# A change to a kernel

A Trainium2 kernel in raw Bass. Each change is traced through the code before it is run; then its result is given, and at the end why.

## The inputs

From the reference program:

~~~python
kernel_name = 'mk_gnn_ffn_d1_gnn_r32_56d0f5'
~~~

The reference program's inputs, by name, type and shape:

~~~text
x: float32 [3125, 256]
src: int32 [53125]
dst: int32 [53125]
L0_gnn_W1a: float32 [256, 512]
L0_gnn_b1a: float32 [512]
L0_gnn_W1b: float32 [512, 512]
L0_gnn_b1b: float32 [512]
L0_gnn_W2a: float32 [512, 512]
L0_gnn_b2a: float32 [512]
L0_gnn_W2b: float32 [512, 256]
L0_gnn_b2b: float32 [256]
L0_gnn_eps1: float32 []
L0_gnn_eps2: float32 []
L0_ffn_Wg: float32 [256, 8]
L0_ffn_bg: float32 [8]
L0_ffn_W1: float32 [8, 256, 512]
L0_ffn_b1: float32 [8, 512]
L0_ffn_W2: float32 [8, 512, 256]
L0_ffn_b2: float32 [8, 256]
~~~

## The kernel

This version passes the check below. Parts that the changes do not touch are left out, as marked.

~~~python
from contextlib import ExitStack
import concourse.bass as bass
from concourse import mybir
F32 = mybir.dt.float32
F32R = mybir.dt.float32r
F16 = mybir.dt.float16
I32 = mybir.dt.int32
U8 = mybir.dt.uint8
ALU = mybir.AluOpType
ACT = mybir.ActivationFunctionType
AX_X = mybir.AxisListType.X
ds = bass.ds
P = 128
LN_EPS = 1e-5
DT = 16
NB = 8
IG = 7
TB = 4
SG = 5
BW = 4
UB = 3
XEARLY = 4
def gnn_moe_kernel(nc, x, src, dst, W1a, b1a, W1b, b1b, W2a, b2a, W2b, b2b, eps1, eps2,
                   Wg, bg, W1, b1, W2, b2, out):
    N, D = x.shape
    H = W1a.shape[1]
    E = Wg.shape[1]
    EDGES = src.shape[0]
    TILES = -(-N // P)
    FULL = N // P
    TAIL = N - FULL * P
    NP = TILES * P
    KD, KH = D // P, H // P
# ... lines 34 to 38 left out
    ATILES = NP // DT
    ITEMS = CHUNKS + ATILES - 1
    IGROUPS = -(-ITEMS // IG)
    ITEMS_PAD = IGROUPS * IG
    IPAD = -(-ITEMS_PAD // 8) * 8
    MC = TILES * DT
    SW = 2 * P
    STRIPS = -(-NP // SW)
    SLAST = NP - (STRIPS - 1) * SW
    BLKS = -(-TILES // BW)
    QG = TILES // SG
# ... lines 50 to 59 left out
    with ExitStack() as ctx:
        def sb(name, shape, dt=F32):
            return ctx.enter_context(nc.sbuf_tensor(name, shape, dt))
        def at(off, name, shape, dt=F32):
            off = -(-off // 32) * 32
            with ExitStack() as s_:
                if off:
                    s_.enter_context(nc.sbuf_tensor(f"{name}_below", [P, off], U8))
                return s_.enter_context(nc.sbuf_tensor(name, shape, dt))
        def S(name):
            return ctx.enter_context(nc.semaphore(name))
        a_d = nc.dram_tensor("a_d", [STRIPS, P, TILES, SW], F32).ap()
        g_d = nc.dram_tensor("g_d", [TILES, P, 2 * H], F32).ap()
        rows_d = nc.dram_tensor("rows_d", [(E * RB + 1) * P, RW], F32).ap()
        w2b = sb("w2b", [P, KH, D])
        b2b_all = sb("b2b_all", [P, D])
        wg = sb("wg", [P, KD, E])
        b1a_c = sb("b1a_c", [P, KH])
        b2a_c = sb("b2a_c", [P, KH])
        b1_c = sb("b1_c", [P, E, KH])
        b1b_c = sb("b1b_c", [P, KH])
        bg_all = sb("bg_all", [P, E])
        scale = sb("scale", [P, 2])
        ident = sb("ident", [P, P])
        ones = sb("ones", [P, P])
        before = sb("before", [P, P])
        expert_id = sb("expert_id", [P, BW, E])
        row_of = sb("row_of", [P, 1])
        region = sb("region", [P, E])
        block_row = sb("block_row", [P, BLOCKS])
        fill = sb("fill", [P, RW])
        stats = sb("stats", [P, TILES, 6])
        mv = sb("mv", [P, TILES, 2])
        ln = sb("ln", [P, 6, TILES])
        per_expert = sb("per_expert", [P, 5, E])
        blocks_i = sb("blocks_i", [P, E], I32)
        ends_i = sb("ends_i", [P, E], I32)
        turns = sb("turns", [P, 2])
        turns_i = sb("turns_i", [P, 1], I32)
        real = sb("real", [P, 1])
        block_expert = sb("block_expert", [P, BLOCKS])
        block_pos = sb("block_pos", [P, 2, BLOCKS])
        block_pos_i = sb("block_pos_i", [P, BLOCKS], I32)
        block_expert_i = sb("block_expert_i", [P, BLOCKS], I32)
        dest = sb("dest", [P, BLOCKS])
# ... lines 105 to 110 stand in the diff
        X2 = STRIP + 2 * TILES * SW * 4 + 18432
        SLOT = 2 * SG * SW * 4
        SLOTS = (X2 - 18432 - 2 * SLOT, X2 - 18432, X2 - 18432 - SLOT)
        assert TILES * 2 * H * 4 <= STRIP and STRIPS % 2 == 1 and 5 * CB * P * 4 <= SLOT and 2 * SLOT <= TILES * SW * 4
        o = 0
        pick_m = [at(o + h * IG * MC * 2, f"pick_m{h}", [P, IG, MC], F16) for h in range(TB)]
        pick_s = [at(o + h * IG * P * 2 + TB * IG * MC * 2, f"pick_s{h}", [P, IG, P], F16) for h in range(TB)]
# ... lines 118 to 124 left out
        begun = at(o, "begun", [P, CB, ATILES], F16)
        o += CB * ATILES * 2
# ... lines 127 to 130 left out
        o += MC * 2
        ones_h = at(o, "ones_h", [P, 2], F16)
        zero = at(o + 32, "zero", [P, 1])
        o += 64
        item_neg = at(o, "item_neg", [P, IPAD])
        o += IPAD * 4
        key_part = at(o, "key_part", [P, IPAD])
# ... lines 138 to 146 stand in the diff
                                      for k, n in enumerate(("edge_s", "edge_d", "e1", "e2", "e3")))
        o += 5 * CB * P * 4
        next_d = at(o, "next_d", [P, CB], I32)
        chunk_id = at(o + 32, "chunk_id", [P, CB])
        span_c = at(o + 64, "span_c", [P, 3, CB])
        o += 128
        item_row = at(o, "item_row", [P, IPAD])
# ... lines 154 to 156 left out
        assert o <= X2
        o = X2 + 20480
        table = at(o, "table", [P, IGROUPS, IG + 1], I32)
        o += IGROUPS * (IG + 1) * 4
        ends = at(o, "ends", [P, ATILES // 2], I32)
        o += ATILES * 2
        assert o <= X2 + TILES * D * 4
        strip = at(STRIP, "strip", [P, 2, TILES, SW], F32R)
        row_i = at(STRIP, "row_i", [P, IPAD], I32)
        row_ends = at(STRIP + IPAD * 4, "row_ends", [P, ATILES])
        xp_f = at(XPO, "xp_f", [P, TILES, 2, D])
        xp = at(XPO, "xp", [P, TILES, 2, D], F32R)
        w1a = at(X2, "w1a", [P, KD, H])
        w1b = at(X2 + KD * H * 4, "w1b", [P, KH, H])
        w2a = at(X2 + (KD + KH) * H * 4, "w2a", [P, KH, H])
        ring = [at(o, f"ring{k}", [P, 2, SG, SW], F32R) for k, o in enumerate(SLOTS)]
        aT = at(Z3, "aT", [P, KD, BW * P])
# ... lines 174 to 182 stand in the diff
        rows = at(Z3 + 8192, "rows", [P, 2, BW, RW])
        gT = at(Z3 + 16448, "gT", [P, BW, KD, P])
        o = Z3 + 20544
        parts = [at(o + k * TILES * E * 4, f"part{k}", [P, TILES, E]) for k in range(7)]
        gates, top, first, second, either, at_, total = parts
        top_i = at(o + 7 * TILES * E * 4, "top_i", [P, TILES, E], mybir.dt.uint32)
        o += 8 * TILES * E * 4
        upto = at(o, "upto", [P, TILES + 1, E])
        o += (TILES + 1) * E * 4
# ... lines 192 to 200 stand in the diff
        b2_all = at(65536, "b2_all", [P, E, D])
        o = 73728
        xb = at(o, "xb", [P, UB, RW])
        o += UB * RW * 4
        yb = at(o, "yb", [P, UB, D])
        o += UB * D * 4
        xbT = at(o, "xbT", [P, KD, P])
        o += KD * P * 4
        w_now = [at(o + u * KD * H * 4, f"w_now{u}", [P, KD, H]) for u in range(UB)]
        o += UB * KD * H * 4
        hbT = [at(o + u * KH * P * 4, f"hbT{u}", [P, KH, P]) for u in range(UB)]
        o += UB * KH * P * 4
        assert o <= STRIP
        psum = ctx.enter_context(nc.psum_tensor("psum", [P, 8 * 512], F32))
        bank = [psum[:, i * 512:(i + 1) * 512] for i in range(8)]
        NWEIGHTS = 13
        edges_in, pad_made, x_in, weights_in, consts = (
            S("edges_in"), S("pad_made"), S("x_in"), S("weights_in"), S("consts"))
        spans_made, cols_made, cols_read, counted, tables_made = (
            S("spans_made"), S("cols_made"), S("cols_read"), S("counted"), S("tables_made"))
        onehots, items_done, bank_free, evac = S("onehots"), S("items_done"), S("bank_free"), S("evac")
        strip_put = [S(f"strip_put{s}") for s in range(STRIPS)]
        stats_made, var_made, root_made, rstd_made, xn_made, xn_hi, xp_made = (
# ... lines 224 to 230 stand in the diff
        gp_in = [S(f"gp_in{q}") for q in range(QG)]
        xs_clear, xs_in, xs_biased = S("xs_clear"), S("xs_in"), S("xs_biased")
        a2T_out, w2b_done, x2_made, x2_var, x2_root, xn2_made, xn2_turned, xn2_out, gate_sum, gate_out = (
            S("a2T_out"), S("w2b_done"), S("x2_made"), S("x2_var"), S("x2_root"), S("xn2_made"), S("xn2_turned"),
            S("xn2_out"), S("gate_sum"), S("gate_out"))
        rows_id, picked, placed, slots_made, ends_made, blocks_made, fill_put = (
            S("rows_id"), S("picked"), S("placed"), S("slots_made"), S("ends_made"), S("blocks_made"), S("fill_put"))
        b2a_in, z_made, z_turned = S("b2a_in"), S("z_made"), S("z_turned")
        scattered = [S(f"scattered{k}") for k in range(2)]
        expert1_in, expert2_in, bias2_in = S("expert1_in"), S("expert2_in"), S("bias2_in")
        block_in = [S(f"block_in{u}") for u in range(UB)]
        bx_turned, bx_out, w_copied, bh, bg_out, by, by_out, dest_made = (
            S("bx_turned"), S("bx_out"), S("w_copied"), S("bh"), S("bg_out"), S("by"), S("by_out"), S("dest_made"))
        block_put = [S(f"block_put{u}") for u in range(UB)]
        out_put = S("out_put")
        dve, act_s, pool_s = S("dve"), S("act_s"), S("pool_s")
        CP = [P] * (CB - 1) + [CLAST]
        def twice(row):
            return row.rearrange("p (i a) -> p i a", a=1).to_broadcast([P, IPAD, 2])
        def tiles_of(b):
# ... lines 251 to 268 stand in the diff
            return QG if s < STRIPS - 2 else 1
        def strips_of(b):
            return range(2 * b, min(2 * b + 2, STRIPS))
        def staged_slot(t):
            return t - DIRECT if DIRECT <= t < FULL else None
        def fill_ends(engine, experts):
            engine.wait_ge(ends_made, 1)
            for e in experts:
                end = engine.value_load(ends_i[0:1, e:e + 1], min_val=e * RB * P, max_val=e * RB * P + N)
                engine.dma_start(rows_d[ds(end, P), :], fill[:, :]).then_inc(fill_put, 16)
# ... lines 279 to 283 left out
        def _(sp):
            C3 = (CB - 1) * P
            sp.wait_ge(pad_made, 3)
            for to, of in ((edge_d, dst), (edge_s, src)):
                sp.dma_start(to[:, 0:CB - 1, :], of[0:C3 * P].rearrange("(b p e) -> p b e", p=P, e=P)).then_inc(edges_in, 16)
                sp.dma_start(to[0:CLAST - 1, CB - 1, :], of[C3 * P:CFULL * P].rearrange("(p e) -> p e", e=P)).then_inc(edges_in, 16)
                sp.dma_start(to[CLAST - 1:CLAST, CB - 1, 0:CTAIL],
                             of[CFULL * P:EDGES].rearrange("(p e) -> p e", p=1)).then_inc(edges_in, 16)
# ... lines 292 to 294 left out
            with nc.allow_non_contiguous_dma(reason="biases as columns, one scalar for all partitions"):
                loads = [
                    (scale[:, 0:1], eps1.rearrange("(a b) -> a b", a=1).to_broadcast([P, 1])),
                    (scale[:, 1:2], eps2.rearrange("(a b) -> a b", a=1).to_broadcast([P, 1])),
# ... lines 299 to 307 left out
                    (b2b_all[:, :], b2b.rearrange("(a n) -> a n", a=1).to_broadcast([P, D])),
                    (bg_all[:, :], bg.rearrange("(a n) -> a n", a=1).to_broadcast([P, E])),
                ]
                assert len(loads) == NWEIGHTS
                for to, of in loads:
                    sp.dma_start(to, of).then_inc(weights_in, 16)
            sp.wait_ge(consts, 19)
            sp.dma_start(rows_d[E * RB * P:(E * RB + 1) * P, :], fill[:, :]).then_inc(fill_put, 16)
            def load_group(L, b, q):
                g = group_of(L, b, q)
                if g >= 3:
                    sp.wait_ge(ring_used, g - 2)
# ... lines 320 to 322 left out
                if width(b) == BW * P:
                    sp.dma_start(ring_of(g)[:, :, :, :].bitcast(F32),
                                 a_d[2 * b:2 * b + 2, :, q * SG:q * SG + SG, :].rearrange("u p s d -> p u s d")).then_inc(ring_in[g % 3], 16)
                else:
                    sp.dma_start(ring_of(g)[:, 0, :, 0:P].bitcast(F32), a_d[2 * b, :, q * SG:q * SG + SG, 0:P]).then_inc(ring_in[g % 3], 16)
            for s in range(STRIPS):
                w = SW if s < STRIPS - 1 else SLAST
                for q in range(parts_of(s)):
                    sp.wait_ge(evac, min((s + 1) * (SW // DT) + 2 * q, ATILES) // 2)
                    ts = slice(q * SG, q * SG + SG) if parts_of(s) > 1 else slice(0, TILES)
                    sp.dma_start(a_d[s, :, ts, 0:w], strip[:, s % 2, ts, 0:w].bitcast(F32)).then_inc(strip_put[s], 16)
# ... lines 334 to 339 left out
            def put_residual(b):
                sp.wait_ge(x2_made, b + 1)
                t0, n = b * BW, len(tiles_of(b))
                if n == BW:
# ... lines 344 to 346 left out
            for L in range(2):
                for b in range(BLKS):
                    for q in range(QG):
                        if group_of(L, b, q) >= 3:
                            load_group(L, b, q)
                        if L == 1 and 1 <= b < BLKS - 1 and q == QG - 1:
                            put_residual(b - 1)
                        if (L, b, q) == (1, 0, 2):
                            sp.wait_ge(ring_used, group_of(1, 0, 0))
                            for j in range(2):
                                sp.wait_ge(g_put[j], 16 * len([t for t in range(DIRECT, FULL) if (t - DIRECT) % 2 == j]))
                            for q_ in range(2, QG):
# ... lines 359 to 365 stand in the diff
                            sp.dma_start(xs[:, 0:FULL, :], x[0:FULL * P, :].rearrange("(t p) d -> p t d", p=P)).then_inc(xs_in, 16)
                            sp.dma_start(xs[0:TAIL, FULL, :], x[FULL * P:N, :]).then_inc(xs_in, 16)
            put_residual(BLKS - 2)
            sp.wait_ge(ring_used, group_of(1, BLKS - 1, 2))
            sp.dma_start(we1[:, :, :, :].rearrange("p e k n -> p (e k) n"),
                         W1.rearrange("e (k p) n -> p (e k) n", p=P)).then_inc(expert1_in, 16)
            sp.wait_ge(ring_used, group_of(1, BLKS - 1, 4))
            sp.dma_start(we2[:, :, :, :].rearrange("p e k n -> p (e k) n"),
                         W2.rearrange("e (k p) n -> p (e k) n", p=P)).then_inc(expert2_in, 16)
            sp.dma_start(b2_all[:, :, :].rearrange("p e d -> p (e d)"),
                         b2.rearrange("e d -> (e d)").rearrange("(a n) -> a n", a=1).to_broadcast([P, E * D])).then_inc(bias2_in, 16)
            put_residual(BLKS - 1)
# ... lines 378 to 387 left out
            for k in range(2):
                sp.wait_ge(scattered[k], 16 * 2 * sum(len(tiles_of(b)) for b in range(k, BLKS, 2)))
# ... lines 390 to 396 left out
        def _(pool):
# ... lines 398 to 402 left out
            pool.iota(chunk_id[:, :], [[P, CB]], base=0, channel_multiplier=1, **f32).then_inc(consts, 1)
            pool.iota(item_h[:, :], [[1, IPAD]], base=0, channel_multiplier=0, **f32).then_inc(consts, 1)
            pool.memset(ones_h[:, :], 1.0).then_inc(consts, 1)
            pool.memset(zero[:, :], 0.0).then_inc(consts, 1)
            pool.iota(item_neg[:, :], [[-512, IPAD]], base=0, channel_multiplier=0, **f32).then_inc(consts, 1)
            pool.iota(item_row[0:1, :], [[1, IPAD]], base=1, channel_multiplier=0, **f32).then_inc(consts, 1)
            pool.iota(col_h[:, :], [[1, MC]], base=0, channel_multiplier=0, **f32).then_inc(consts, 1)
            pool.memset(ones[:, :], 1.0).then_inc(consts, 1)
            pool.memset(ident[:, :], 0.0).then_inc(consts, 1)
            pool.iota(expert_id[:, :, :], [[0, BW], [1, E]], base=0, channel_multiplier=0, **f32).then_inc(consts, 1)
            pool.iota(block_row[:, :], [[P, BLOCKS]], base=0, channel_multiplier=0, **f32).then_inc(consts, 1)
            pool.iota(row_of[:, :], [[1, 1]], base=0, channel_multiplier=1, **f32).then_inc(consts, 1)
            pool.iota(region[:, :], [[RB * P, E]], base=0, channel_multiplier=0, **f32).then_inc(consts, 1)
            pool.memset(fill[:, 0:D], 0.0).then_inc(consts, 1)
            pool.iota(fill[:, D:D + 1], [[1, 1]], base=NP, channel_multiplier=1, **f32).then_inc(consts, 1)
            pool.iota(put_before[:, :, 0:1], [[16, BTURNS], [0, 1]], base=-16, channel_multiplier=0, **f32).then_inc(consts, 1)
            pool.iota(put_before[:, :, 1:UB], [[16, BTURNS], [0, UB - 1]], base=0, channel_multiplier=0, **f32).then_inc(consts, 1)
            pool.wait_ge(consts, 17)
            pool.affine_select(out=ident[:, :], in_=ident[:, :], compare_op=ALU.not_equal, fill=1.0,
# ... lines 422 to 441 stand in the diff
                pool.dma_start(g_d[t, :, :], g_st[:, j, :, :].rearrange("p k n -> p (k n)").bitcast(F32)).then_inc(g_put[j], 16)
            pool.wait_ge(down, TILES)
            pool.memset(xs[:, FULL, :], 0.0).then_inc(xs_clear, 1)
            pool.wait_ge(xs_in, 32)
            pool.tensor_tensor(xs[:, :, :], xs[:, :, :],
                               b2b_all[:, :].rearrange("p (t d) -> p t d", t=1).to_broadcast([P, TILES, D]),
                               ALU.add).then_inc(xs_biased, 1)
            for b in range(BLKS):
                k, n = b % 2, len(tiles_of(b))
                if b >= 2:
                    pool.wait_ge(scattered[k], 16 * 2 * BW * (b // 2))
                else:
                    pool.wait_ge(ring_used, group_of(1, 0, 0))
                pool.iota(rows[:, k, 0:n, D:D + 1], [[P, n], [0, 1]], base=b * BW * P, channel_multiplier=1, **f32).then_inc(rows_id, 1)
                pool.wait_ge(rows_id, b + 1)
                pool.wait_ge(slots_made, b + 1)
                for j, t in enumerate(tiles_of(b)):
# ... lines 459 to 463 left out
            pool.wait_ge(out_put, 16 * BLKS)
            def add_rows(u):
                pool.nop(nofuse=True)
                pool.indirect_dma_start(out[:, :], bass.IndirectOffsetOnAxis(dest_i[:, u:u + 1], 0), yb[:, u, :], None,
                                        bounds_check=N - 1, oob_is_err=False,
                                        compute_op=ALU.add).then_inc(block_put[u], 16)
# ... lines 470 to 488 left out
        def _(act):
# ... lines 490 to 505 left out
            def norm(t):
                act.activation(xp_f[:, t, 1, :], xp_f[:, t, 1, :], ACT.Identity,
                               bias=ln[:, 5, t:t + 1], scale=ln[:, 4, t:t + 1]).then_inc(xn_made, 1)
# ... lines 509 to 512 left out
            for p in range(ATILES // 2):
# ... lines 514 to 519 left out
                act.wait_ge(items_done, act.snap(end, min_val=1, max_val=ITEMS_PAD))
                act.copy(strip[:, s % 2, :, c * DT:(c + 2) * DT].rearrange("p s (t d) -> p t s d", t=2),
                         pair(p).rearrange("p t (s d) -> p t s d", d=DT)).then_inc(evac, 1)
                if p + NB // 2 < ATILES // 2:
                    act.wait_ge(evac, p + 1)
# ... lines 525 to 534 left out
            def take_sums(b):
                act.wait_ge(ring_used, group_of(0, b, QG))
                for f in range(KD):
                    act.copy(aT[:, f, 0:width(b)], bank[(b % 2) * KD + f][:, 0:width(b)]).then_inc(aT_out, 1)
            def relus(b, sem, to, bias, done):
                for m in range(KH):
                    act.wait_ge(sem, b * KH + m + 1)
                    act.activation(to[:, m, 0:width(b)], bank[4 + m][:, 0:width(b)], ACT.Relu, bias=bias[:, m:m + 1]).then_inc(done, 1)
            def round_g(b):
                for j, t in enumerate(tiles_of(b)):
                    act.wait_ge(down, t + 1)
                    n = staged_slot(t)
                    if n is None:
                        act.copy(gp[:, t, 0, :], bank[4 + j]).then_inc(g_hi, 1)
                    else:
                        if n >= 2:
                            act.wait_ge(g_put[n % 2], 16 * (n // 2))
                        act.copy(g_st[:, n % 2, 0, :], bank[4 + j]).then_inc(g_hi, 1)
# ... lines 553 to 560 left out
            def residual(b):
                act.wait_ge(ring_used, group_of(1, b, QG))
                if b:
                    act.wait_ge(w2b_done, b * BW)
# ... lines 565 to 571 left out
            def take_turned(b):
                n = len(tiles_of(b))
                act.wait_ge(xn2_turned, b + 1)
                for h in range(0, n, 2):
                    k = min(2, n - h)
                    act.copy(gT[:, h:h + k, :, :].rearrange("p j k n -> p (j k n)"),
                             bank[(b % 2) * 4 + 2 + h // 2][:, 0:k * D]).then_inc(xn2_out, 1)
# ... lines 579 to 590 left out
            def take_x(m, c):
                act.wait_ge(bx_turned, m * UB + (c + 1))
                act.copy(xbT[:, :, :], bank[3][:, 0:KD * P].rearrange("p (k n) -> p k n", k=KD)).then_inc(bx_out, 1)
# ... lines 594 to 618 left out
        def _(pe):
            HALVES = ((0, 512), (512, IPAD - 512))
            pe.wait_ge(consts, 19)
            pe.wait_ge(spans_made, 1)
            for o_, n in HALVES:
                for b in range(CB):
                    mm = pe.matmul(psum[0:1, 3072 + o_:3072 + o_ + n], ones_h[0:CP[b], 0:1], from_c[0:CP[b], b, o_:o_ + n],
                                   start=(b == 0), stop=(b == CB - 1))
            for b in range(CB):
                mm = pe.matmul(psum[0:1, 3072 + IPAD:3072 + IPAD + ATILES], ones_h[0:CP[b], 0:1], begun[0:CP[b], b, :],
                               start=(b == 0), stop=(b == CB - 1))
            mm.then_inc(counted, 1)
            pe.wait_ge(spans_made, 2)
            for k, of in enumerate((edge_h, edge_k, edge_l)):
                for o_, n in HALVES:
                    for b in range(CB):
                        mm = pe.matmul(psum[:, k * 1024 + o_:k * 1024 + o_ + n], of[0:CP[b], b, :], in_c[0:CP[b], b, o_:o_ + n],
                                       start=(b == 0), stop=(b == CB - 1))
                mm.then_inc(cols_made, 1)
# ... lines 638 to 640 left out
            for g in range(IGROUPS):
# ... lines 642 to 645 left out
                pe.wait_ge(bank_free, pe.snap(turn, min_val=1, max_val=ATILES // 2))
                pe.wait_ge(onehots, g + 1)
                for k in range(IG):
                    off = pe.snap(reg[k], min_val=0, max_val=(NB - 1) * 512)
                    pe.matmul(psum[:, ds(off, MC)], pick_s[h][:, k, :], pick_m[h][:, k, :], start=False, stop=False,
                              skip_group_check=True).then_inc(items_done, 1)
            def sums(L, b, q):
                g, w, pieces = group_of(L, b, q), width(b), (xp, gp)[L]
# ... lines 654 to 672 stand in the diff
                pe.wait_ge(g_lo, b * BW)
                for m in range(KH):
                    for k in range(KD):
                        mm = pe.matmul(bank[4 + m][:, 0:width(b)], w1a[:, k, m * P:m * P + P], aT[:, k, 0:width(b)],
                                       start=(k == 0), stop=(k == KD - 1))
                    mm.then_inc(up, 1)
            def mid_product(b):
                pe.wait_ge(up_out, (b + 1) * KH)
                for m in range(KH):
                    for k in range(KH):
                        mm = pe.matmul(bank[4 + m][:, 0:width(b)], w1b[:, k, m * P:m * P + P], hT[:, k, 0:width(b)],
                                       start=(k == 0), stop=(k == KH - 1))
                    mm.then_inc(mid, 1)
            def down_product(b, js):
                pe.wait_ge(mid_out, (b + 1) * KH)
                for j in js:
                    if b * BW + j >= TILES:
                        continue
# ... lines 691 to 696 stand in the diff
                sums(0, 0, q)
            pe.wait_ge(evac, ATILES // 2)
            pe.wait_ge(weights_in, 16 * NWEIGHTS)
            for b in range(BLKS):
                L, nb = after(0, b)
                if L == 1:
                    pe.wait_ge(aT_out, (b + 1) * KD)
                elif nb >= 2:
                    pe.wait_ge(aT_out, (nb - 1) * KD)
                sums(L, nb, 0)
                up_product(b)
                sums(L, nb, 1)
                mid_product(b)
                if L == 0:
                    sums(L, nb, 2)
                    down_product(b, (0, 1))
                    sums(L, nb, 3)
                    down_product(b, (2, 3))
                    sums(L, nb, 4)
                else:
                    down_product(b, (0,))
                    for q in range(2, QG):
                        pe.wait_ge(gp_in[q], 16)
                        if q == QG - 1:
                            pe.wait_ge(g_lo, TILES)
                        sums(L, nb, q)
            def out_product(b):
                pe.wait_ge(a2T_out, (b + 1) * KH)
                for j, t in enumerate(tiles_of(b)):
                    for k in range(KH):
                        mm = pe.matmul(bank[(b % 2) * 4 + j // 2][:, (j % 2) * D:(j % 2) * D + D], a2T[:, k, j * P:j * P + P],
                                       w2b[:, k, :], start=(k == 0), stop=(k == KH - 1))
                    mm.then_inc(w2b_done, 1)
            def turn_rows(b):
                pe.wait_ge(xn2_made, b + 1)
                for j, t in enumerate(tiles_of(b)):
                    for k in range(KD):
                        mm = pe.transpose(bank[(b % 2) * 4 + 2 + j // 2][:, (j % 2) * D + k * P:(j % 2) * D + k * P + P],
                                          rows[:, b % 2, j, k * P:k * P + P], ident[:, :])
                mm.then_inc(xn2_turned, 1)
            def gate(b):
                n = len(tiles_of(b))
                pe.wait_ge(xn2_out, min((b + 1) * 2, 2 * BLKS - 1))
                for j in range(n):
                    for k in range(KD):
                        mm = pe.matmul(bank[(b % 2) * 4][:, j * E:j * E + E], gT[:, j, k, :], wg[:, k, :],
                                       start=(k == 0), stop=(k == KD - 1))
                mm.then_inc(gate_sum, 1)
            def place(b):
                pe.wait_ge(picked, b + 1)
                n = len(tiles_of(b))
                chosen = either[:, b * BW:b * BW + n, :].rearrange("p t e -> p (t e)")
                to = bank[(b % 2) * 4 + 1]
                pe.matmul(to[:, 0:n * E], before[:, :], chosen, start=True, stop=True)
                pe.matmul(to[:, BW * E:BW * E + n * E], ones[:, :], chosen, start=True, stop=True).then_inc(placed, 1)
            def last_sums(q):
                b = BLKS - 1
# ... lines 754 to 768 stand in the diff
                for f in range(KH):
                    mm = pe.transpose(bank[((BLKS - 1) % 2) * 4 + 1][:, f * P:f * P + P], a2T[:, KH - 1, f * P:f * P + P], ident[:, :])
                mm.then_inc(z_turned, 1)
            for b in range(BLKS - 2):
                if b >= 1:
                    pe.wait_ge(slots_made, b)
# ... lines 775 to 783 left out
            b = BLKS - 2
# ... lines 785 to 787 left out
            for q in range(1, QG - 1):
                last_sums(q)
            turn_rows(b)
            last_sums(QG - 1)
# ... lines 792 to 798 left out
            def turn_x(m, c):
                u = c % UB
                pe.wait_ge(block_in[u], m * 16 + (c // UB + 1) * 16)
                for k in range(KD):
                    mm = pe.transpose(bank[3][:, k * P:k * P + P], xb[:, u, k * P:k * P + P], ident[:, :])
                mm.then_inc(bx_turned, 1)
            def first_product(m, c):
# ... lines 806 to 810 left out
                for q in range(KH):
                    for k in range(KD):
                        mm = pe.matmul(bank[u][:, q * P:q * P + P], w_now[u][:, k, q * P:q * P + P], xbT[:, k, :],
                                       start=(k == 0), stop=(k == KD - 1))
                mm.then_inc(bh, 1)
            def second_product(m, c):
# ... lines 817 to 820 left out
                for k in range(KH):
                    pe.wait_ge(bg_out, m * (UB * KH) + (c * KH + k + 1))
                    mm = pe.matmul(bank[5 + u][:, 0:D], hbT[u][:, k, :], we2[:, ds(e, 1), k, :].rearrange("p e n -> p (e n)"),
                                   start=(k == 0), stop=(k == KH - 1))
                mm.then_inc(by, 1)
# ... lines 826 to 844 left out
        def _(v):
            made = [0]
            def then(ins):
                made[0] += 1
                ins.then_inc(dve, 1)
                v.wait_ge(dve, made[0])
            v.wait_ge(edges_in, 16 * 9)
            v.wait_ge(consts, 7)
# ... lines 853 to 863 left out
            for b in range(CB):
                r = slice(0, CP[b])
                v.tensor_scalar(from_c[r, b, :], item_h[r, :], start_[r, b:b + 1], None, ALU.is_ge)
                ins = v.tensor_scalar(begun[r, b, :], item_h[r, 0:ATILES], first_[r, b:b + 1], None, ALU.is_ge)
# ... lines 868 to 873 left out
            for b0, b1, n in ((0, CB - 1, P), (CB - 1, CB, CLAST)):
# ... lines 875 to 881 left out
                ins = v.tensor_tensor(edge_k[r, bs, :], e3[r, bs, :], edge_d[r, bs, :], ALU.add)
            ins.then_inc(spans_made, 1)
# ... lines 884 to 892 left out
            v.tensor_scalar(table[one, :, IG:IG + 1], table[one, :, IG:IG + 1], 1, None, ALU.add).then_inc(tables_made, 1)
# ... lines 894 to 896 left out
            v.memset(ends[one, ATILES // 2 - 1:ATILES // 2], ITEMS_PAD).then_inc(tables_made, 1)
# ... lines 898 to 905 left out
            def rstd_of(lo, hi, roots, n_roots, made_sem):
# ... lines 907 to 909 left out
                v.tensor_tensor(mean, st[1], st[4], ALU.add)
                v.tensor_tensor(half_gap, st[1], st[4], ALU.subtract)
                then(v.tensor_tensor(veps, st[2], st[5], ALU.add))
                v.tensor_scalar(mean, mean, 0.5, None, ALU.mult)
                then(v.tensor_scalar(half_gap, half_gap, 0.5, None, ALU.mult))
                v.tensor_scalar(veps, veps, 1.0 / D, LN_EPS, ALU.mult, ALU.add)
                then(v.tensor_tensor(half_gap, half_gap, half_gap, ALU.mult))
                v.tensor_tensor(veps, veps, half_gap, ALU.add).then_inc(made_sem, 1)
                v.wait_ge(roots, n_roots)
                then(v.reciprocal(rec, root))
                then(v.tensor_tensor(quo, veps, rec, ALU.mult))
                then(v.tensor_tensor(quo, quo, root, ALU.add))
                then(v.tensor_scalar(quo, quo, 0.5, None, ALU.mult))
                then(v.reciprocal(rstd, quo))
            def onehot_group(i, h):
                def tables(to, of, n):
                    return v.tensor_tensor(to[h][:, :, :].rearrange("p k (c a) -> p k c a", a=2),
                                           of[:, ds(i, IG), :].rearrange("p k (c a) -> p k c a", c=1).to_broadcast([P, IG, n // 2, 2]),
# ... lines 928 to 931 left out
            v.wait_ge(consts, 19)
# ... lines 933 to 935 left out
            with v.Fori(1, IGROUPS // TB) as n:
                v.bn_stats(stats[:, ds(n + (XEARLY - 1), 1), :].rearrange("p t k -> p (t k)"),
                           xp_f[:, ds(n + (XEARLY - 1), 1), 1, :].rearrange("p t d -> p (t d)"))
                for h in range(TB):
                    v.wait_ge(items_done, n * (TB * IG) + (h - TB + 1) * IG)
                    onehot_group(n * (TB * IG) + h * IG, h)
            for g in range(IGROUPS - IGROUPS % TB, IGROUPS):
                v.wait_ge(items_done, (g - TB + 1) * IG)
# ... lines 944 to 950 stand in the diff
            def parts_of_x(ts):
                for t in range(ts[0], ts[-1] + 2):
                    if t in ts:
                        v.wait_ge(xn_made, t + 1)
                        v.tensor_copy(xp[:, t, 0, :], xp_f[:, t, 1, :]).then_inc(xn_hi, 1)
                    if t - 1 in ts:
# ... lines 957 to 984 stand in the diff
                if L == 0:
                    for q in range(1, QG):
                        diag(L, nb, q)
                    L2, nb2 = after(L, nb)
                    diag(L2, nb2, 0)
                    rest_of_g(b)
                else:
                    rest_of_g(b)
                    for q in range(1, QG):
                        diag(L, nb, q)
                    diag(1, 1, 0)
            def add_residual(b):
                if b == 0:
                    v.wait_ge(xs_biased, 1)
                for j, t in enumerate(tiles_of(b)):
                    if j % 2 == 0:
                        v.wait_ge(w2b_done, min(t + 2, TILES))
                    ins = v.tensor_tensor(xs[:, t, :], xs[:, t, :], bank[(b % 2) * 4 + j // 2][:, (j % 2) * D:(j % 2) * D + D], ALU.add)
                ins.then_inc(x2_made, 1)
                v.wait_ge(x2_made, b + 1)
            def norm_block(b):
                ts = tiles_of(b)
                lo, hi = ts[0], ts[-1] + 1
                for t in ts:
                    ins = v.bn_stats(stats[:, t, :], xs[:, t, :])
                then(ins)
                rstd_of(lo, hi, x2_root, b + 1, x2_var)
                if b >= 2:
                    v.wait_ge(scattered[b % 2], 16 * 2 * BW * (b // 2))
                for j, t in enumerate(ts):
                    ins = v.tensor_scalar(rows[:, b % 2, j, 0:D], xs[:, t, :], mv[:, t, 0:1], ln[:, 4, t:t + 1],
                                          ALU.subtract, ALU.mult)
                ins.then_inc(xn2_made, 1)
            def pick_block(b):
                n = len(tiles_of(b))
                t0 = b * BW
                ts = slice(t0, t0 + n)
                v.wait_ge(gate_sum, b + 1)
                ins = v.tensor_tensor(gates[:, ts, :], bank[(b % 2) * 4][:, 0:n * E].rearrange("p (t e) -> p t e", e=E),
                                      bg_all[:, :].rearrange("p (t e) -> p t e", t=1).to_broadcast([P, n, E]), ALU.add)
                ins.then_inc(gate_out, 1)
                v.wait_ge(gate_out, b + 1)
                for t in range(t0, t0 + n):
                    ins = v.max(top[:, t, :], gates[:, t, :])
                then(ins)
                for t in range(t0, t0 + n):
                    ins = v.max_index(top_i[:, t, :], top[:, t, :], gates[:, t, :])
                then(ins)
                then(v.tensor_copy(top[:, ts, :], top_i[:, ts, :]))
                for k, pick in enumerate((first, second)):
                    ins = v.tensor_tensor(pick[:, ts, :], expert_id[:, 0:n, :], top[:, ts, k:k + 1].to_broadcast([P, n, E]),
                                          ALU.is_equal)
                then(ins)
                if b == BLKS - 1:
                    then(v.tensor_tensor(either[:, ts, :], first[:, ts, :], second[:, ts, :], ALU.add))
                    v.tensor_scalar(either[:, FULL, :], either[:, FULL, :], real[:, :], None, ALU.mult).then_inc(picked, 1)
                else:
                    v.tensor_tensor(either[:, ts, :], first[:, ts, :], second[:, ts, :], ALU.add).then_inc(picked, 1)
            def place_block(b):
                n = len(tiles_of(b))
                t0 = b * BW
                ts = slice(t0, t0 + n)
                to = bank[(b % 2) * 4 + 1]
                v.wait_ge(placed, b + 1)
                then(v.tensor_copy(total[:, ts, :], to[:, BW * E:BW * E + n * E].rearrange("p (t e) -> p t e", e=E)))
                for e in range(E):
                    ins = v.tensor_tensor_scan(upto[:, t0 + 1:t0 + n + 1, e], total[:, ts, e], total[:, ts, e],
# ... lines 1052 to 1054 left out
                for pick in (first, second):
                    ins = v.tensor_tensor(pick[:, ts, :], pick[:, ts, :], at_[:, ts, :], ALU.mult)
                then(ins)
                for k, pick in enumerate((first, second)):
                    ins = v.tensor_reduce(slot[:, k, ts], pick[:, ts, :], AX_X, ALU.add)
                then(ins)
                v.tensor_copy(slot_i[:, :, ts], slot[:, :, ts]).then_inc(slots_made, 1)
# ... lines 1062 to 1079 left out
            v.wait_ge(ring_used, group_of(1, b + 1, QG))
            v.tensor_tensor(a2T[:, KH - 1, :], bank[((b + 1) % 2) * 4], b2a_all[:, :], ALU.add).then_inc(z_made, 1)
# ... lines 1082 to 1118 left out
            def prepare(m, c):
                i, u = m * UB + c, c % UB
                v.wait_ge(block_in[u], m * 16 + (c // UB + 1) * 16)
                v.tensor_copy(dest[:, ds(i, 1)], xb[:, u, D:D + 1]).then_inc(dest_made, 1)
# ... lines 1123 to 1126 left out
            def take_y(m, c):
# ... lines 1128 to 1134 left out
                v.tensor_tensor(yb[:, u, :], bank[5 + u][:, 0:D], b2_all[:, ds(e, 1), :].rearrange("p e d -> p (e d)"),
                                ALU.add).then_inc(by_out, 1)
# ... lines 1137 to 1169 left out
~~~

## The check

Each version is built for the chip and then run in the instruction-level simulator with its race detector on. The run must end, and the outputs must be finite and agree with the reference within bounds. A version can fail by a data race, a semaphore race, a deadlock, NaN or inf, wrong values, a read of memory that it has not written, or a refusal by the build. The simulator fills memory that was never written with NaN and refuses most reads of bytes that still belong to an earlier tile.

## Change 1, to the kernel above

~~~diff
--- before.py
+++ after.py
@@ -105,6 +105,10 @@
         dest_i = sb("dest_i", [P, UB], I32)
         put_before = sb("put_before", [P, BTURNS, UB])
         put_upto = sb("put_upto", [P, BLOCKS], I32)
+        ident_r = sb("ident_r", [P, P], F32R)
+        lo_c = sb("lo_c", [P, TILES])
+        def group_of(L, b, q):
+            return (L * BLKS + b) * QG + q
         XPO = DIRECT * 2 * H * 4
         STRIP = XPO + TILES * 2 * D * 4
         Z3 = STRIP
@@ -138,9 +142,9 @@
         o += IPAD * 4
         key, src_low = (at(o + k * IPAD * 4, n, [P, IPAD, 2], F16) for k, n in enumerate(("key", "src_low")))
         o += 2 * IPAD * 4
-        diag_p = at(o, "diag_p", [P, P])
-        ring_first = at(o + 512, "ring_first", [P, 2, SG, SW], F32R)
-        o += 512 + 32 + SLOT
+        diag_p = at(X2 - 2048, "diag_p", [P, BW, P])
+        ring_first = at(o, "ring_first", [P, 2, SG, SW], F32R)
+        o += 32 + SLOT
         assert IPAD * 4 % 32 == 0 and o <= XPO
         o = X2 - 18432
         edge_s, edge_d, e1, e2, e3 = (at(o + k * CB * P * 4, n, [P, CB, P], I32)
@@ -174,9 +178,12 @@
         hT = at(Z3 + 4096, "hT", [P, KH, BW * P])
         h2T = at(Z3 + 12288, "h2T", [P, KH, BW * P])
         g_st = at(Z3 + 20480, "g_st", [P, 2, 2, H], F32R)
-        diag_lo = at(X2 - 4608, "diag_lo", [P, 2, BW, P], F32R)
-        diag_f = at(X2 - 512, "diag_f", [P, P])
-        assert Z3 + 28672 <= SLOTS[0]
+        own1 = at(X2 - 8192, "own1", [P, BW, D], F32R)
+        own2 = at(X2 - 8192, "own2", [P, BW, H], F32R)
+        own = (own1, own2)
+        diag_f = at(Z3 + 28672, "diag_f", [P, P])
+        own_lo = (at(X2 - 4096, "own_lo1", [P, D]), at(Z3 + 28672, "own_lo2", [P, H]))
+        assert Z3 + 28672 + 4 * H <= SLOTS[0] and SLOTS[1] + SLOT <= X2 - 8192
         gp = at(0, "gp", [P, TILES, 2, H], F32R)
         xs = at(X2, "xs", [P, TILES, D])
         a2T = at(Z3, "a2T", [P, KH, BW * P])
@@ -192,9 +199,8 @@
         slot = at(o, "slot", [P, 2, TILES])
         slot_i = at(o + 224, "slot_i", [P, 2, TILES], I32)
         o += 448
-        b2a_all = at(o, "b2a_all", [P, H])
-        o += H * 4 + 32
-        assert o <= SLOTS[0]
+        assert o <= Z3 + 28672
+        b2a_all = at(SLOTS[group_of(1, BLKS - 1, 0) % 3] + SLOT // 2, "b2a_all", [P, H])
         block_cmp = at(SLOTS[1], "block_cmp", [P, 2, BLOCKS, E])
         we1 = at(0, "we1", [P, E, KD, H])
         we2 = at(32768, "we2", [P, E, KH, D])
@@ -224,7 +230,7 @@
             S("stats_made"), S("var_made"), S("root_made"), S("rstd_made"), S("xn_made"), S("xn_hi"), S("xp_made"))
         ring_in = [S(f"ring_in{s}") for s in range(3)]
         scale_made, diag_sum = S("scale_made"), S("diag_sum")
-        ring_used, diag_made = S("ring_used"), S("diag_made")
+        ring_used, own_made, first_diag, ident_made = S("ring_used"), S("own_made"), S("first_diag"), S("ident_made")
         aT_out, up, up_out, mid, mid_out, down, g_hi, g_lo = (
             S("aT_out"), S("up"), S("up_out"), S("mid"), S("mid_out"), S("down"), S("g_hi"), S("g_lo"))
         g_put = [S(f"g_put{j}") for j in range(2)]
@@ -251,18 +257,16 @@
             return range(b * BW, min(b * BW + BW, TILES))
         def width(b):
             return len(tiles_of(b)) * P
-        def group_of(L, b, q):
-            return (L * BLKS + b) * QG + q
         def after(L, b):
             return (L, b + 1) if b + 1 < BLKS else (L + 1, 0)
         def diag_of(b, q):
             return [t for t in tiles_of(b) if t // SG == q]
-        diag_upto, n_ = {}, 0
+        own_upto, n_ = {}, 0
         for L_ in range(2):
             for b_ in range(BLKS):
                 for q_ in range(QG):
                     n_ += len(diag_of(b_, q_))
-                    diag_upto[L_, b_, q_] = n_
+                    own_upto[L_, b_, q_] = n_
         def ring_of(g):
             return ring[g % 3] if g else ring_first
         def parts_of(s):
@@ -359,7 +363,7 @@
                                 ts = [t for t in range(DIRECT, FULL) if t // SG == q_]
                                 sp.dma_start(gp[:, ts[0]:ts[-1] + 1, :, :].rearrange("p t k n -> p t (k n)").bitcast(F32),
                                              g_d[ts[0]:ts[-1] + 1, :, :].rearrange("t p n -> p t n")).then_inc(gp_in[q_], 16)
-                        if (L, b, q) == (1, 0, 4):
+                        if (L, b, q) == (1, BLKS - 1, 0):
                             sp.dma_start(b2a_all[:, :], b2a.rearrange("(a n) -> a n", a=1).to_broadcast([P, H])).then_inc(b2a_in, 16)
                         if (L, b, q) == (1, 0, 3):
                             sp.wait_ge(xs_clear, 1)
@@ -422,20 +426,21 @@
                                base=0, pattern=[[-1, P]], channel_multiplier=1).then_inc(consts, 1)
             pool.affine_select(out=before[:, :], in_=ones[:, :], compare_op=ALU.is_gt, fill=0.0,
                                base=0, pattern=[[1, P]], channel_multiplier=-1).then_inc(consts, 1)
+            pool.wait_ge(consts, 19)
+            pool.tensor_copy(ident_r[:, :], ident[:, :]).then_inc(ident_made, 1)
             pool.wait_ge(weights_in, 16 * NWEIGHTS)
             pool.tensor_scalar(scale[:, :], scale[:, :], 1.0, None, ALU.add).then_inc(scale_made, 1)
             pool.wait_ge(scale_made, 1)
             pool.wait_ge(ring_in[0], 16)
             for j in range(BW):
                 here = ring_first[:, j // 2, j, (j % 2) * P:(j % 2) * P + P]
-                pool.tensor_scalar(diag_p[:, :], ident[:, :], scale[:, 0:1], None, ALU.mult).then_inc(diag_sum, 1)
+                pool.tensor_scalar(diag_p[:, j, :], ident[:, :], scale[:, 0:1], None, ALU.mult).then_inc(diag_sum, 1)
                 pool.wait_ge(diag_sum, 3 * j + 1)
-                pool.tensor_tensor(diag_p[:, :], diag_p[:, :], here.bitcast(F32), ALU.add).then_inc(diag_sum, 1)
+                pool.tensor_tensor(diag_p[:, j, :], diag_p[:, j, :], here.bitcast(F32), ALU.add).then_inc(diag_sum, 1)
                 pool.wait_ge(diag_sum, 3 * j + 2)
-                pool.tensor_copy(here, diag_p[:, :]).then_inc(diag_sum, 1)
+                pool.tensor_copy(here, diag_p[:, j, :]).then_inc(diag_sum, 1)
                 pool.wait_ge(diag_sum, 3 * j + 3)
-                pool.tensor_tensor(diag_lo[:, 0, j, :], diag_p[:, :], here.bitcast(F32), ALU.subtract).then_inc(diag_made, 1)
-                pool.wait_ge(diag_made, j + 1)
+                pool.tensor_tensor(diag_p[:, j, :], diag_p[:, j, :], here.bitcast(F32), ALU.subtract).then_inc(first_diag, 1)
             for t in range(DIRECT, FULL):
                 j = staged_slot(t) % 2
                 pool.wait_ge(g_lo, t + 1)
@@ -654,19 +659,30 @@
                 F = (KD, KH)[L]
                 base = ((b % 2) * KD, (b % 2) * 4)[L]
                 pe.wait_ge(ring_in[g % 3], 16 * (g // 3 + 1))
-                if diag_of(b, q):
-                    pe.wait_ge(diag_made, diag_upto[L, b, q])
+                at_end = (L, b) == (0, 0)
+                if at_end:
+                    pe.wait_ge(first_diag, BW)
+                elif diag_of(b, q):
+                    pe.wait_ge(own_made, own_upto[L, b, q])
+                def own_rest(j, last):
+                    for f in range(F):
+                        mm = pe.matmul(bank[base + f][:, j * P:j * P + P], own[L][:, j, f * P:f * P + P], ident_r[:, :],
+                                       start=False, stop=last)
+                    return mm
                 for s in range(q * SG, q * SG + SG):
-                    mine = s in tiles_of(b)
+                    mine = s in tiles_of(b) and not at_end
                     for k in range(2):
                         for f in range(F):
-                            last = s == TILES - 1 and k == 1
+                            last = s == TILES - 1 and k == 1 and not mine and not at_end
                             to, of = bank[base + f], pieces[:, s, k, f * P:f * P + P]
                             moving = (ring_of(g)[:, :, s % SG, :] if w == BW * P else ring_of(g)[:, 0, s % SG, 0:P])
-                            mm = pe.matmul(to[:, 0:w], of, moving, start=(s == 0 and k == 0), stop=last and not mine)
-                            if mine:
-                                j = s - b * BW
-                                mm = pe.matmul(to[:, j * P:j * P + P], of, diag_lo[:, (L * BLKS + b) % 2, j, :], start=False, stop=last)
+                            mm = pe.matmul(to[:, 0:w], of, moving, start=(s == 0 and k == 0), stop=last)
+                    if mine:
+                        mm = own_rest(s - b * BW, s == TILES - 1)
+                if at_end and q == QG - 1:
+                    pe.wait_ge(own_made, BW)
+                    for j in range(BW):
+                        mm = own_rest(j, j == BW - 1)
                 mm.then_inc(ring_used, 1)
             def up_product(b):
                 pe.wait_ge(aT_out, (b + 1) * KD)
@@ -691,6 +707,7 @@
                     for k in range(KH):
                         mm = pe.matmul(bank[4 + j], h2T[:, k, j * P:j * P + P], w2a[:, k, :], start=(k == 0), stop=(k == KH - 1))
                     mm.then_inc(down, 1)
+            pe.wait_ge(ident_made, 1)
             pe.wait_ge(evac, (ATILES - NB) // 2 + 1)
             for q in range(QG):
                 pe.wait_ge(xp_made, (q + 1) * SG)
@@ -754,15 +771,14 @@
                 g, to = group_of(1, b, q), bank[(b % 2) * 4]
                 pe.wait_ge(ring_in[g % 3], 16 * (g // 3 + 1))
                 if diag_of(b, q):
-                    pe.wait_ge(diag_made, diag_upto[1, b, q])
+                    pe.wait_ge(own_made, own_upto[1, b, q])
                 for s in range(q * SG, q * SG + SG):
                     mine = s in tiles_of(b)
                     for k in range(2):
-                        last = s == TILES - 1 and k == 1
                         mm = pe.matmul(to, ring_of(g)[:, 0, s % SG, 0:P], gp[:, s, k, :], start=(s == 0 and k == 0),
-                                       stop=last and not mine)
-                        if mine:
-                            mm = pe.matmul(to, diag_lo[:, (BLKS + b) % 2, 0, :], gp[:, s, k, :], start=False, stop=last)
+                                       stop=s == TILES - 1 and k == 1 and not mine)
+                    if mine:
+                        mm = pe.matmul(to, ident_r[:, :], own2[:, 0, :], start=False, stop=s == TILES - 1)
                 mm.then_inc(ring_used, 1)
             def turn_z():
                 pe.wait_ge(z_made, 1)
@@ -944,7 +960,7 @@
                 onehot_group(g * IG, g % TB)
             for t in range(XEARLY + IGROUPS // TB - 1, TILES):
                 v.bn_stats(stats[:, t, :], xp_f[:, t, 1, :])
-            then(v.memset(diag_f[:, 0:1], 0.0))
+            then(v.memset(real[:, :], 0.0))
             rstd_of(0, TILES, root_made, 1, var_made)
             v.scalar_tensor_tensor(out=ln[:, 5, :], in0=mv[:, :, 0], scalar=-1.0, in1=ln[:, 4, :], op0=ALU.mult,
                                    op1=ALU.mult).then_inc(rstd_made, 1)
@@ -957,28 +973,42 @@
                         v.wait_ge(xn_hi, t)
                         v.tensor_tensor(xp[:, t - 1, 1, :], xp_f[:, t - 1, 1, :], xp[:, t - 1, 0, :].bitcast(F32),
                                         ALU.subtract).then_inc(xp_made, 1)
+            def own_term(L, j, t):
+                pieces, to = (xp, gp)[L], own[L][:, j, :]
+                small = own_lo[L][:, :]
+                then(v.tensor_scalar(small, pieces[:, t, 1, :].bitcast(F32), lo_c[:, t:t + 1], None, ALU.mult))
+                v.scalar_tensor_tensor(out=to, in0=pieces[:, t, 0, :].bitcast(F32), scalar=lo_c[:, t:t + 1], in1=small,
+                                       op0=ALU.mult, op1=ALU.add).then_inc(own_made, 1)
             def diag(L, b, q):
-                g = group_of(L, b, q)
-                if diag_of(b, q):
+                g, ts = group_of(L, b, q), diag_of(b, q)
+                if ts:
                     v.wait_ge(ring_in[g % 3], 16 * (g // 3 + 1))
-                for t in diag_of(b, q):
+                    if L == 1 and any(staged_slot(t) is not None for t in ts):
+                        v.wait_ge(gp_in[q], 16)
+                for t in ts:
                     j = t - b * BW
                     here = ring_of(g)[:, j // 2, t % SG, (j % 2) * P:(j % 2) * P + P]
+                    v.wait_ge(own_made, own_upto[L, b, q] - len(ts) + ts.index(t))
                     then(v.scalar_tensor_tensor(out=diag_f[:, :], in0=ident[:, :], scalar=scale[:, L:L + 1], in1=here.bitcast(F32),
                                                 op0=ALU.mult, op1=ALU.add))
                     then(v.tensor_copy(here, diag_f[:, :]))
-                    ins = v.tensor_tensor(diag_lo[:, (L * BLKS + b) % 2, j, :], diag_f[:, :], here.bitcast(F32), ALU.subtract)
-                    ins.then_inc(diag_made, 1)
-                    v.wait_ge(diag_made, diag_upto[L, b, q] - len(diag_of(b, q)) + diag_of(b, q).index(t) + 1)
+                    then(v.tensor_tensor(diag_f[:, :], diag_f[:, :], here.bitcast(F32), ALU.subtract))
+                    then(v.tensor_reduce(lo_c[:, t:t + 1], diag_f[:, :], AX_X, ALU.add))
+                    own_term(L, j, t)
             def rest_of_g(b):
                 for j, t in enumerate(tiles_of(b)):
                     n = staged_slot(t)
                     v.wait_ge(g_hi, t + 1)
                     hi, lo = ((gp[:, t, k, :] for k in range(2)) if n is None else (g_st[:, n % 2, k, :] for k in range(2)))
                     v.tensor_tensor(lo, bank[4 + j], hi.bitcast(F32), ALU.subtract).then_inc(g_lo, 1)
-            assert diag_upto[0, 0, 0] == BW
+            assert own_upto[0, 0, 0] == BW
             parts_of_x(range(TILES))
-            v.wait_ge(diag_made, BW)
+            v.wait_ge(xp_made, TILES)
+            v.wait_ge(first_diag, BW)
+            then(v.tensor_reduce(lo_c[:, 0:BW], diag_p[:, :, :], AX_X, ALU.add))
+            for t in range(BW):
+                v.wait_ge(own_made, t)
+                own_term(0, t, t)
             diag(0, 1, 0)
             for b in range(BLKS):
                 L, nb = after(0, b)
~~~

### Trace

1. Hunks in order.
 - Adds `ident_r` (F32R, 512 B) and `lo_c`, and moves `group_of` up.
 - Moves `diag_p` to X2-2048 with BW slices; `ring_first` starts 512 B lower.
 - Replaces `diag_lo` by `own1`/`own2` at X2-8192, `own_lo1` at X2-4096, `own_lo2` at Z3+28672; `diag_f` moves to Z3+28672.
 - `b2a_all` moves into the second half of a ring slot.
 - Semaphore `diag_made` becomes `own_made`, `first_diag`, `ident_made`; `diag_upto` becomes `own_upto`.
 - The b2a load moves to (1, BLKS-1, 0).
 - Pool copies `ident_r` and fills four `diag_p` slices.
 - PE `sums` and `last_sums` add one identity product per own tile; block (0,0) does it at its end.
 - The Vector memset goes to `real`; `own_term` and a new `diag` appear.

2. Sizes. `QG` reaches q=4 and SG=5, so TILES=25, BLKS=7, the last block having one tile. Two 256-column halves per bank give D=256. The `h2T` span of 8192 B at KH*512*4 gives KH=4, H=512. SLOT = 2*5*256*4 = 10240. X2 = STRIP+69632. Relative to STRIP, SLOTS = 30720, 51200, 40960.

3. Asserts. Z3+28672+2048 = 30720, equal to SLOTS[0]. SLOTS[1]+SLOT = 61440 = X2-8192. Parts: 20544 + 6400 (E=8) + 832 + 448 = 28224 ≤ 28672. All hold. The total SBUF sum needs DIRECT and other unseen values, so it cannot be formed; growth is 640 B.

4. Does `diag_f`, now inside the strip buffer (slot 1 spans 25600..51200), hit a strip still leaving? Its first write is in `diag(0,1,0)`, after `ring_in[2]` reaches 32, the load of group 5. That load waited for `ring_used` 3, hence for group 2, which landed at STRIP+40960 in the same strip slot. The guard for that earlier load is in lines left out; the new write inherits it.

5. `diag_f` and `own_lo2` share bytes. Each tile of `diag` starts with `v.wait_ge(own_made, own_upto[L, b, q] - len(ts) + ts.index(t))`, which covers the last reader of `small`. Inside a tile, the reduce out of `diag_f` is under `then` before `small` is written. That pair is ordered.

6. `b2a_all`: group_of(1,6,0) = 65, 65 % 3 = 2. With width 128 the load fills only `ring_of(g)[:, 0, :, 0:P]`, inside the first 5120 B, and `b2a_all` starts at 5120. Group 65's `load_group` waited `ring_used` 63, so group 62, the last full-width user of slot 2, is finished. Group 68 is narrow too. Safe.

7. Arithmetic. Off the diagonal the adjacency holds counts, so the low part is only on the diagonal and a row sum gives it. `own.T @ ident_r` gives [feature, node], which matches `bank[base + f][:, j * P:...]`. In `last_sums`, `ident_r` as stationary and `own2[:, 0, :]` as moving give [node, 512], one bank. Both operands are F32R. `ident_r` is written after `consts` 19 and PE waits `ident_made` 1. Values are right if the bytes are.

8. Counts. The first four `own_term` calls take `own_made` to 4, and PE at (0,0,4) waits for `own_made` BW = 4. Vector needs `xp_made` 25 and `first_diag` 4, neither of which depends on group 4. No cycle.

9. Reuse of `own`. The old `diag_lo` had a parity index `(L * BLKS + b) % 2`; `own[L][:, j, :]` has none. What holds Vector back from overwriting a tile PE still reads? Only `v.wait_ge(ring_in[g % 3], 16 * (g // 3 + 1))`, whose load waited `sp.wait_ge(ring_used, g - 2)`, so groups up to g-3 are complete. Middle trip: block 1 tile 4 is read in group 5; block 2 tile 8 is in q=1, group 11, which implies group 8 done. Safe there.

10. First trip. Block (0,0) no longer reads its own terms in group 0. `if at_end and q == QG - 1:` puts them in group 4, reading `own1[:, 0..3, :]`. Vector then runs `diag(0, 1, 0)`: g=5, ts=[4], j=0. Its waits are `ring_in[2]` ≥ 32 (implying `ring_used` ≥ 3, groups 0..2), `own_made` ≥ 4 (its own) and its `dve` counts. It then calls `own_term(0, 0, 4)`, writing `own1[:, 0, :]`. PE reads those bytes in group 4 after `own_made` ≥ 4. No wait puts the Vector write after `ring_used` 5. This is a write-after-read pair on different engines with no order, and if Vector gets there first PE adds tile 4's term to tile 0.

11. Could some other edge close it? Lines 320-322 of `load_group` are left out; the printed slot-reuse wait is `g - 2`. The Vector lines from `v.wait_ge(first_diag, BW)` through `diag(0, 1, 0)` are all printed and hold none. The Trainium skill's architecture overview states that engines run in parallel and synchronize only through semaphores, so program placement gives nothing.

12. Layer change. Block (0,6) owns tile 24, read in q=4, group 34, from `own1[:, 0, :]` at X2-8192. In the b=5 trip Vector runs `diag(1, 0, 0)`, g=35, whose load implies groups up to 32. It writes `own2[:, 0, :]`, 2048 B from X2-8192, over `own1[:, 0, :]`. Group 34 is not awaited here either: a second unordered pair of the same kind.

13. Later block: (1,5) tile 20 is read in group 64 (q=4), and (1,6) tile 24 in group 69, implying 66 done. Closed.

14. Ranking. The step 10 pair is met first, on every schedule as a missing order; step 12 follows. Wrong values could result, but the race detector should report the unordered access to `own1` first. The remaining doubt is the unseen lines of `load_group`. The forecast is a data race.

Verdict before the run: it fails with a data race (chance of passing: 9 in 100).

### Result

The version failed with a data race.

~~~text
RaceCondition: Single-core race (core 0)
WRITE(own1) without proper synchronization with prior op READ(own1) which is PE instruction #753, but this WRITE is only synchronized with PE instructions through #712.
Prior Instruction I-7599 :  PE Matmult wait:S[own_made]>=4 out=[dt.float32@psum_set:[[4096, 128], [1, 128]]] in=[dt.float32r@ident_r_set:[[128, 128], [1, 128]], dt.float32r@own1_set:[[1024, 128], [1, 128]]] start_tensor_calc=False stop_tensor_calc=False tile_size=(128, 128) tile_position=(0, 0) 
Current Instruction I-11211 : DVE TensorScalarPtr wait:S[dve]>=33 out=[dt.float32r@own1_set:[[1024, 128], [1, 256]]] in=[dt.float32@xp_set+2048:[[12800, 128], [1, 256]], dt.float32@lo_c_set+4:[[25, 128], [1, 1]], dt.float32@own_lo1_set:[[256, 128], [1, 256]]] op0=AluOpType.mult reverse0=False op1=AluOpType.add reverse1=False apply_transpose=False is_tensor_scalar_addr=False is_scalar_tensor_tensor=True is_tensor_tensor_scan=False negate_second_output=False  update:S[own_made]++1
Prior Instruction Traceback:
  File 
~~~

## Trying a fix

Steps 10 and 12 hold. The prior read is PE #753, under `own_made` >= 4; the write, with offsets xp+2048 and lo_c+4, is tile 4's, and Vector is synchronized only through #712. Both hand-overs need the preceding block's last `ring_used`: 5 and 35.

~~~diff
--- before.py
+++ after.py
@@ -983,4 +983,6 @@
                 g, ts = group_of(L, b, q), diag_of(b, q)
                 if ts:
+                    if (L, b) in ((0, 1), (1, 0)):
+                        v.wait_ge(ring_used, group_of(L, b, 0))
                     v.wait_ge(ring_in[g % 3], 16 * (g // 3 + 1))
                     if L == 1 and any(staged_slot(t) is not None for t in ts):
~~~

Counts 5 and 35 put Vector's writes after groups 4 and 34, the last readers. Group 4 needs only `own_made` 4, and group 34 only `own_made` 25, both made earlier; neither needs `rest_of_g(5)`, so no cycle appears in the printed lines. Other reuses are at least five groups apart. No bytes are added. The main doubt is a second fault in left-out lines, such as where `real` is set relative to its new memset. Chance of passing: 80 in 100.

The patched version passed the check.

The run confirms that the first race is gone and that no second fault shows; the patched version was not run on a chip. The patch cures the fault, but gives up the overlap of both `diag` calls' arithmetic with groups 4 and 34. The wait at 35 was not tested alone. "Group 4 needs only `own_made` 4" is false, like its twin for 34: `sums` also waits for `ring_in`. The doubt over `real` guessed at left-out lines.

## Why change 1 failed

The rule is that engines run in parallel and only semaphores order them; the Trainium skill's architecture overview gives it. Before the change, the index `(L * BLKS + b) % 2` put neighbouring blocks in different halves of `diag_lo`, across the layer change too, so no wait was needed there. A chip could be harmed: if Vector gets there first, tile 4's term enters tile 0's sum (not run).

The trace in hindsight. The forecast was right. Step 10 decided it, naming the exact buffer, slice, tile and the limit of groups 0..2, which the message confirms.

Step 9 is false where it says "Only `v.wait_ge(ring_in[g % 3], ...)`" holds Vector back. `rest_of_g` also waits for `g_hi`: before tile 8, `g_hi` 4 already implies group 8. Its closure stands. Step 1 is false where it gives `sums` one identity product per own tile: `own_rest` issues one per feature block, `F` in all (2 in layer 0, 4 in layer 1), and only `last_sums` issues one.

Step 11 rested on left-out `load_group` lines; the result settles that they add no edge here. Step 4 leaned on a left-out strip guard. The message does not speak to it, and the patched version passed with those addresses unchanged.

Step 12's second pair follows from the printed lines, provided that the left-out lines 320-322 of `load_group` add no wait for group 35; no run showed it alone: `g_hi` 20 from `rest_of_g(4)` implies only group 28, and the ring only group 32, while the read is in group 34. The patched version waits for that group before `diag(1, 0, 0)` writes.

To carry over. When a change removes a buffer's second copy, or moves its reads later, recompute which reads the next writer's waits prove finished. Here the second pair needed only the lost copy, with no read deferred. Repeat this for every buffer placed at the same address.
